# A change to a kernel

A Trainium2 kernel in Tile for eight cores. Each change is traced through the code before it is run; then its result is given, and at the end why.

## The inputs

From the reference program:

~~~python
kernel_name = 'mk_recurrent_d1_jaxref_r4_4f911b'
~~~

The reference program's inputs, by name, type and shape, before any split over the cores:

~~~text
L0_attn_X: bfloat16 [2, 2048, 512]
L0_attn_ln_g: bfloat16 [512]
L0_attn_ln_b: bfloat16 [512]
L0_attn_Wq: bfloat16 [512, 512]
L0_attn_bq: bfloat16 [512]
L0_attn_Wk: bfloat16 [512, 512]
L0_attn_bk: bfloat16 [512]
L0_attn_Wv: bfloat16 [512, 512]
L0_attn_bv: bfloat16 [512]
L0_attn_Wo: bfloat16 [512, 512]
L0_attn_bo: bfloat16 [512]
L0_ffn_w_fc: bfloat16 [1280, 512]
L0_ffn_w_proj: bfloat16 [512, 1280]
~~~

## The kernel

This version passes the check below.

~~~python
import math
import concourse.bass as bass
from concourse import mybir
from concourse.libnrt import TRN2_NUM_CORES_PER_NODE, PhysicalAddress
from concourse.masks import make_identity
from concourse.libnrt import get_dma_mask_from_physical, logical_to_physical_core_id
from concourse.kernels.custom_comms.operand import DstId, remote_transfer
AF = mybir.ActivationFunctionType
ALU = mybir.AluOpType
AX = mybir.AxisListType
F32 = mybir.dt.float32
BF16 = mybir.dt.bfloat16
PSUM = bass.MemoryType.PSUM
GROUP = [list(range(8))]
D = 512
H = 1280
EPS = 1e-5
SHIFT = 88.0
SHIFT0 = 60.0
DELTA = EPS * EPS / (1.0 + EPS)
RS_MIN = 1e-32
GUARD_ENG = mybir.ALL_ENGINES
NODE = TRN2_NUM_CORES_PER_NODE
PHASES = [
    (256, 512, [[0, 1], [2, 3], [4, 5], [6, 7], [9, 8], [10, 12, 11], [13, 14, 15]]),
    (128, 256, [[0, 1, 2, 3], [5, 4, 6, 7]]),
    (0, 128, [[1, 0, 2, 3]]),
]
def input_shard_spec():
    ax = ("core_b", "hbm")
    return {"L0_ffn_w_fc": (None, ax), "L0_ffn_w_proj": (ax, None)}
def _phys(lg, node_id_4):
    return logical_to_physical_core_id(lg, node_id_4, trn_type="TRN2")
def _phys_table():
    a = [_phys(i, 0) for i in range(NODE)]
    b = [_phys(i, 1) for i in range(NODE)]
    return a == b
def _arms(tc):
    same = _phys_table()
    return tc.SwitchCoreId([mybir.EngineType.Pool], n=NODE if same else 4 * NODE)
def _engines(ps, pds, per):
    masks = [get_dma_mask_from_physical(ps, pd) for pd in pds]
    taken, res = 0, [0] * len(pds)
    for i in sorted(range(len(pds)), key=lambda i: bin(masks[i]).count("1")):
        free = masks[i] & ~taken
        mine = [e for e in range(16) if free >> e & 1][:per]
        assert len(mine) == per
        res[i] = sum(1 << e for e in mine)
        taken |= res[i]
    return res
def _dst(pd):
    pa = PhysicalAddress.from_phys(pd)
    return DstId(rid=pa.rid, pnc=pa.pnc)
def kernel(tc, ins, outs):
    nc = tc.nc
    X = ins["L0_attn_X"]
    out = outs[0]
    pid = nc.partition_id()
    bb = pid // 4
    rr = pid % 4
    with (
        tc.manual_schedule(),
        tc.tile_pool(name="const", bufs=1) as cp,
        tc.tile_pool(name="big", bufs=1) as bp,
        tc.tile_pool(name="P", bufs=3) as Pp,
        tc.tile_pool(name="Pd", bufs=1) as Pd,
        tc.tile_pool(name="S", bufs=3, space=PSUM) as sp,
        tc.tile_pool(name="av", bufs=1, space=PSUM) as ap_,
        tc.tile_pool(name="misc", bufs=1, space=PSUM) as mp,
    ):
        pre_cm = tc.tile_pool(name="pre", bufs=1)
        pre = pre_cm.__enter__()
        xt = bp.tile([128, 4, D], BF16, name="xt")
        xv = X.rearrange("b (t p r) d -> p b r t d", r=4, p=128)
        for t in (0, 2):
            nc.sync.dma_start(
                out=xt[:, t : t + 2, :],
                in_=xv[:, bass.ds(bb, 1), bass.ds(rr, 1), t : t + 2, :].rearrange("p a c t d -> p (a c t) d"),
            )
        wk = pre.tile([128, 4, D], BF16, name="wk")
        wv = pre.tile([128, 4, D], BF16, name="wv")
        wq = pre.tile([128, 4, D], BF16, name="wq")
        wo = bp.tile([128, 4, D], BF16, name="wo")
        lng = cp.tile([128, 4], BF16, name="lng")
        lnb = cp.tile([128, 4], BF16, name="lnb")
        bq = cp.tile([128, 4], BF16, name="bq")
        bk = cp.tile([128, 4], BF16, name="bk")
        bvb = cp.tile([128, D], BF16, name="bvb")
        bob = cp.tile([128, D], BF16, name="bob")
        wfl = bp.tile([128, 2, 5, 128], BF16, name="wfl")
        wpl = bp.tile([128, 2, 128, 5], BF16, name="wpl")
        def wview(n):
            return ins[n].rearrange("(c p) n -> p c n", p=128)
        nc.sync.dma_start(out=wk[:], in_=wview("L0_attn_Wk"))
        nc.sync.dma_start(out=wv[:], in_=wview("L0_attn_Wv"))
        nc.sync.dma_start(out=bvb[:], in_=ins["L0_attn_bv"][:].partition_broadcast(128))
        nc.sync.dma_start(out=wq[:], in_=wview("L0_attn_Wq"))
        nc.sync.dma_start(out=wfl[:], in_=ins["L0_ffn_w_fc"].rearrange("(s p k) d -> p s k d", s=2, k=5))
        nc.sync.dma_start(
            out=wpl[:].rearrange("d s p k -> d (s p k)"), in_=ins["L0_ffn_w_proj"][:, :]
        )
        onesb = cp.tile([128, 512], BF16, name="onesb")
        nc.vector.memset(onesb[:], 1.0)
        warm = cp.tile([128, 1], F32, name="warm")
        nc.scalar.activation(warm[:], onesb[:, 0:1], AF.Sqrt)
        delta = cp.tile([128, 1], F32, name="delta")
        nc.vector.memset(delta[:], DELTA)
        ident = cp.tile([128, 128], BF16, name="ident")
        make_identity(nc, ident[:])
        with nc.allow_non_contiguous_dma(reason="small vectors"):
            for tl, n in ((lng, "L0_attn_ln_g"), (lnb, "L0_attn_ln_b"), (bk, "L0_attn_bk"), (bq, "L0_attn_bq")):
                nc.gpsimd.dma_start(out=tl[:], in_=ins[n].rearrange("(c p) -> p c", p=128))
        masks = cp.tile([128, 4, 32], BF16, name="masks")
        nc.gpsimd.memset(masks[:], 3.0e38)
        for rp in range(4):
            if rp > 0:
                nc.gpsimd.affine_select(
                    out=masks[32 * rp : 32 * rp + 32, 0:rp, :],
                    in_=masks[32 * rp : 32 * rp + 32, 0:rp, :],
                    pattern=[[0, rp], [1, 32]], compare_op=ALU.is_gt, fill=0.0, base=0, channel_multiplier=-1,
                )
            nc.gpsimd.affine_select(
                out=masks[32 * rp : 32 * rp + 32, rp:4, :],
                in_=masks[32 * rp : 32 * rp + 32, rp:4, :],
                pattern=[[0, 4 - rp], [1, 32]], compare_op=ALU.is_ge, fill=0.0, base=0, channel_multiplier=-1,
            )
        part = cp.tile([128, 2], F32, name="part")
        onesf = cp.tile([128, 128], F32, name="onesf")
        nc.gpsimd.memset(onesf[:], 1.0)
        nind = cp.tile([128, 128], BF16, name="nind")
        nc.gpsimd.memset(nind[:], 0.0)
        for h in range(4):
            nc.gpsimd.memset(nind[32 * h : 32 * h + 32, 32 * h : 32 * h + 32], -1.0)
        capr = cp.tile([128, 128], F32, name="capr")
        nc.gpsimd.memset(capr[:], 0.0)
        nc.gpsimd.memset(capr[:, 0:1], 1.0e30)
        nc.gpsimd.memset(capr[:, 1:2], 20.0)
        msk = cp.tile([128, 32], BF16, name="msk")
        XgT = pre.tile([128, 4, D], BF16, name="XgT")
        xnT = bp.tile([128, 4, D], BF16, name="xnT")
        xn = pre.tile([128, 4, D], BF16, name="xn")
        KS = pre.tile([128, 4, D], BF16, name="KS")
        VS = pre.tile([128, 4, 4, 4, 33], BF16, name="VS")
        QT = bp.tile([128, 4, D], BF16, name="QT")
        KA = bp.tile([128, 4, 4, D], BF16, name="KA")
        VA = bp.tile([128, 4, 4, 4, 4, 33], BF16, name="VA")
        nc.gpsimd.memset(VS[:].rearrange("p m t h d -> p (m t h) d")[:, :, 32:33], 1.0)
        gsm = cp.tile([128, 4], F32, name="gsm")
        lngf = cp.tile([128, 4], F32, name="lngf")
        lnbf = cp.tile([128, 4], F32, name="lnbf")
        bqf = cp.tile([128, 4], F32, name="bqf")
        bkf = cp.tile([128, 4], F32, name="bkf")
        wfS = bp.tile([128, 10, 128], BF16, name="wfS")
        wpS = bp.tile([128, 10, 128], BF16, name="wpS")
        tf = bp.tile([128, H], BF16, name="tf")
        tp_ = bp.tile([128, H], BF16, name="tp_")
        tg = bp.tile([128, H], BF16, name="tg")
        wfA = bp.tile([128, 4, 10, 128], BF16, name="wfA")
        wpA = bp.tile([128, 4, 10, 128], BF16, name="wpA")
        pall = cp.tile([128, 8, 2], F32, name="pall")
        mrow = cp.tile([128, 4, 128], BF16, name="mrow")
        wps = mp.tile([128, D], F32, name="wps", tag="m")
        def keep_warm(n):
            for _ in range(n):
                nc.tensor.matmul(wps[:], lhsT=onesb[:, 0:128], rhs=onesb[:], start=True, stop=True)
        keep_warm(20)
        st = cp.tile([128, 4, 6], F32, name="st")
        mv = cp.tile([128, 4, 2], F32, name="mv")
        t1 = cp.tile([128, 4], F32, name="t1")
        t2 = cp.tile([128, 4], F32, name="t2")
        aa = cp.tile([128, 4], F32, name="aa")
        nma = cp.tile([128, 4], F32, name="nma")
        def stats(t):
            nc.vector.bn_stats(out=st[:, t, :], in_=xt[:, t, :])
        def aggr(t):
            nc.vector.bn_aggr(out=mv[:, t, :], in_=st[:, t, :])
        def rstd(ts):
            nc.scalar.activation(aa[:, ts], mv[:, ts, 1], AF.Sqrt, bias=delta[:])
            nc.vector.reciprocal(aa[:, ts], aa[:, ts])
        def neg_ma(ts):
            nc.vector.scalar_tensor_tensor(
                out=nma[:, ts], in0=mv[:, ts, 0], scalar=-1.0, in1=aa[:, ts], op0=ALU.mult, op1=ALU.mult
            )
        def norm(t):
            nc.vector.tensor_scalar(
                out=xn[:, t, :], in0=xt[:, t, :], scalar1=mv[:, t, 0:1], scalar2=aa[:, t : t + 1],
                op0=ALU.subtract, op1=ALU.mult,
            )
        stats(0)
        stats(1)
        aggr(0)
        aggr(1)
        stats(2)
        rstd(slice(0, 2))
        neg_ma(slice(0, 2))
        nc.scalar.activation(xn[:, 0, :], xt[:, 0, :], AF.Identity, scale=aa[:, 0:1], bias=nma[:, 0:1])
        stats(3)
        aggr(2)
        aggr(3)
        nc.scalar.activation(aa[:, 2:4], mv[:, 2:4, 1], AF.Sqrt, bias=delta[:])
        norm(1)
        nc.vector.reciprocal(aa[:, 2:4], aa[:, 2:4])
        norm(2)
        norm(3)
        nc.scalar.activation(warm[:], onesb[:, 0:1], AF.Exp)
        tpa = sp.tile([128, 2, 512], BF16, name="S", tag="S")
        tpb = ap_.tile([128, 2, 512], BF16, name="av", tag="av")
        tps = [tpa[:, 0, :], tpa[:, 1, :], tpb[:, 0, :], tpb[:, 1, :]]
        for t in (0, 1, 2, 3):
            for c in (0, 2, 1, 3):
                nc.tensor.transpose(
                    tps[c][:, t * 128 : (t + 1) * 128], xn[:, t, c * 128 : (c + 1) * 128], ident[:]
                )
        keep_warm(2)
        nc.vector.tensor_scalar(
            out=lngf[:], in0=lng[:], scalar1=(1.0 + EPS) ** -0.5, scalar2=None, op0=ALU.mult
        )
        nc.vector.tensor_copy(lnbf[:], lnb[:])
        for c in range(4):
            pt = tps[c]
            if c < 2:
                nc.vector.tensor_scalar(
                    out=XgT[:, c, :], in0=pt, scalar1=lngf[:, c : c + 1], scalar2=lnbf[:, c : c + 1],
                    op0=ALU.mult, op1=ALU.add,
                )
            else:
                nc.scalar.activation(
                    XgT[:, c, :], pt, AF.Identity, scale=lngf[:, c : c + 1], bias=lnbf[:, c : c + 1]
                )
        nc.vector.tensor_copy(bkf[:], bk[:])
        nc.vector.tensor_copy(bqf[:], bq[:])
        for c in (2, 3, 0, 1):
            nc.scalar.copy(xnT[:, c, :], tps[c])
        nc.scalar.activation(
            tf[:, 0:640].rearrange("p (b d) -> p b d", d=64),
            wfl[:].rearrange("p s k d -> p (s k) d")[:, :, bass.ds(bb * 64, 64)], AF.Abs, accum_out=part[:, 0:1],
        )
        nc.scalar.activation(
            tp_[:, 0:640], wpl[:].rearrange("p s a k -> p (s a k)")[:, bass.ds(bb * 640, 640)], AF.Abs,
            accum_out=part[:, 1:2],
        )
        def k_proj(m, ps, act):
            for kc in (0, 2, 1, 3):
                nc.tensor.matmul(
                    ps, lhsT=wk[:, kc, m * 128 : (m + 1) * 128], rhs=XgT[:, kc, :],
                    start=(kc == 0), stop=(kc == 3),
                )
                yield 263
            if act:
                nc.scalar.activation(
                    KS[:, m, :].rearrange("p (q k) -> p k q", k=16), ps.rearrange("p (k q) -> p k q", q=32),
                    AF.Identity, bias=bkf[:, m : m + 1],
                )
            else:
                nc.vector.tensor_scalar(
                    out=KS[:, m, :].rearrange("p (q k) -> p k q", k=16),
                    in0=ps.rearrange("p (k q) -> p k q", q=32), scalar1=bkf[:, m : m + 1], scalar2=None, op0=ALU.add
                )
        def v_proj(m, ps):
            for t in range(4):
                for kc in range(4):
                    nc.tensor.matmul(
                        ps[:, 128 * t : 128 * t + 128], lhsT=XgT[:, kc, t * 128 : (t + 1) * 128],
                        rhs=wv[:, kc, 128 * m : 128 * m + 128], start=(kc == 0), stop=(kc == 3),
                    )
                    yield 66
            nc.vector.tensor_tensor(
                out=VS[:, m, :, :, 0:32], in0=ps.rearrange("p (t h d) -> p t h d", t=4, d=32),
                in1=bvb[:, 128 * m : 128 * m + 128].rearrange("p (h d) -> p h d", d=32).unsqueeze(1)
                .to_broadcast([128, 4, 4, 32]), op=ALU.add,
            )
        def q_proj(m, ps):
            for kc in range(4):
                nc.tensor.matmul(
                    ps, lhsT=wq[:, kc, m * 128 : (m + 1) * 128], rhs=XgT[:, kc, :],
                    start=(kc == 0), stop=(kc == 3),
                )
                yield 263
            nc.vector.tensor_scalar(
                out=QT[:, m, :], in0=ps, scalar1=bqf[:, m : m + 1], scalar2=1.0 / math.sqrt(32.0),
                op0=ALU.add, op1=ALU.mult,
            )
        pr_ = cp.tile([128, 4, 128], BF16, name="pr_")
        def send_kv(cc, m, k=True, v=True):
            for arm in _arms(tc):
                lg = arm.logical
                rank = lg % 4
                ps = arm.pa.phys
                pds = [_phys(lg - rank + i, arm.node_id_4) for i in range(4)]
                eng = _engines(ps, pds, 4)
                if k:
                    cc.remote_dma_fused([
                        remote_transfer(
                            dst_ids=[_dst(pd)], dma_engine_mask=e, remote_sem=cc.sems[m].sem,
                            src=KS[:, m, :], dst=KA[:, m, rank, :],
                        )
                        for pd, e in zip(pds, eng)
                    ])
                if not v:
                    continue
                cc.remote_dma_fused([
                    remote_transfer(
                        dst_ids=[_dst(pd)], dma_engine_mask=e, remote_sem=cc.sems[4 + m].sem,
                        src=VS[32 * a : 32 * a + 32, m].rearrange("p t h d -> p (t h d)"),
                        dst=VA[32 * rank : 32 * rank + 32, m, a].rearrange("p t h d -> p (t h d)"),
                    )
                    for pd, es in zip(pds, eng)
                    for a, e in enumerate(1 << n for n in range(16) if es >> n & 1)
                ])
            if k:
                cc.wait_inc(cc.sems[m], 16, acquire=[KA[:, m]])
            if v:
                cc.wait_inc(cc.sems[4 + m], 16, acquire=[VA[:, m]])
        END = -1.0
        def run(g):
            for _ in g:
                pass
        def wmisc(shape=[128, D], dt=F32):
            return mp.tile(shape, dt, name="mm", tag="m")
        mean = cp.tile([128, 2], F32, name="mean")
        thr = cp.tile([128, 2], F32, name="thr")
        nthr = cp.tile([128, 2], F32, name="nthr")
        def tern_gt(dst, src, c):
            nc.vector.tensor_scalar(out=dst[:], in0=src, scalar1=thr[:, c : c + 1], scalar2=None, op0=ALU.is_gt)
        def tern_lt(src, c):
            nc.vector.tensor_scalar(out=tg[:], in0=src, scalar1=nthr[:, c : c + 1], scalar2=None, op0=ALU.is_lt)
        def tern_sub(dst):
            nc.vector.tensor_tensor(out=dst[:], in0=dst[:], in1=tg[:], op=ALU.subtract)
        def mean_units(ptot):
            nc.tensor.matmul(ptot, lhsT=onesf[:], rhs=pall[:].rearrange("p r f -> p (r f)"), start=True, stop=True)
            nc.vector.tensor_reduce(out=mean[:], in_=ptot.rearrange("p (r f) -> p f r", f=2), op=ALU.add, axis=AX.X)
            nc.vector.tensor_scalar(
                out=mean[:], in0=mean[:], scalar1=1.0 / (H * D), scalar2=1e-5, op0=ALU.mult, op1=ALU.max
            )
            nc.vector.tensor_scalar(out=thr[:], in0=mean[:], scalar1=0.7, scalar2=None, op0=ALU.mult)
            nc.vector.tensor_scalar(out=nthr[:], in0=mean[:], scalar1=-0.7, scalar2=None, op0=ALU.mult)
        cc_cm = tc.collective(
            replica_groups=GROUP, alternate_barrier_sems=True,
            shared_outs=[KA[:], VA[:], pall[:], wfA[:], wpA[:]], sems=11,
        )
        cc = cc_cm.__enter__()
        tk0 = sp.tile([128, 2, 512], F32, name="S", tag="S")
        run(k_proj(0, tk0[:, 0, :], False))
        tv0 = sp.tile([128, 2, 512], F32, name="S", tag="S")
        run(v_proj(0, tv0[:, 0, :]))
        send_kv(cc, 0, v=False)
        send_kv(cc, 0, k=False)
        cc.remote_dma_broadcast_einops(pall[:], part[:], remote_sem=cc.sems[8], repeat="R p f -> S p R f")
        cc.wait_inc(cc.sems[8], 16, acquire=[pall[:]])
        tq = wmisc()
        run(q_proj(0, tq[:]))
        tk1 = ap_.tile([128, D], F32, name="av", tag="av")
        run(k_proj(1, tk1[:], True))
        tv1 = sp.tile([128, 2, 512], F32, name="S", tag="S")
        run(v_proj(1, tv1[:, 0, :]))
        send_kv(cc, 1)
        nc.vector.tensor_copy(msk[:], masks[:, bass.ds(rr, 1), :].rearrange("p a b -> p (a b)"))
        nc.vector.tensor_scalar(out=t1[:], in0=mv[:, :, 1], scalar1=DELTA, scalar2=None, op0=ALU.add)
        nc.vector.tensor_scalar(out=t2[:], in0=mv[:, :, 1], scalar1=EPS, scalar2=None, op0=ALU.add)
        nc.vector.reciprocal(t2[:], t2[:])
        nc.vector.tensor_tensor(out=t2[:], in0=t2[:], in1=t1[:], op=ALU.mult)
        steps = []
        for pi, (q0, q1, sl) in enumerate(PHASES):
            for m in range(4):
                for si, kbs in enumerate(sl):
                    pieces, runs, scol, pcol = [], [], 0, 0
                    for kb in kbs:
                        v0 = max(q0, 32 * kb)
                        j0 = v0 // 128
                        pad = v0 - 128 * j0
                        w = q1 - v0
                        if pad or not runs:
                            runs.append([scol, pcol + pad, 0])
                        pieces.append((kb, v0, w, scol, pcol, pad, j0))
                        runs[-1][2] += w
                        scol += w
                        pcol += pad + w
                    steps.append(dict(pi=pi, q0=q0, q1=q1, m=m, si=si, last=si == len(sl) - 1,
                                      first=si == 0, pieces=pieces, runs=runs, scol=scol, pcol=pcol,
                                      pads=tuple((p[4], p[5]) for p in pieces if p[5])))
        pad_tiles = {}
        def ptile(s):
            if not s["pads"]:
                return Pp.tile([128, 4, 512], BF16, name="P", tag="P")
            key = (s["pads"], s["pcol"], s["m"] % 2)
            if key not in pad_tiles:
                nm = "Pd%d" % len(pad_tiles)
                tl = Pd.tile([128, 4, s["pcol"]], BF16, name=nm, tag=nm, bufs=1)
                for pc, pad in s["pads"]:
                    nc.gpsimd.memset(tl[:, :, pc : pc + pad], 0.0)
                pad_tiles[key] = tl
            return pad_tiles[key]
        for s in steps:
            if s["pads"]:
                ptile(s)
        AVn = bp.tile([128, 4, D], BF16, name="AVn")
        rs = cp.tile([128, 4, 16], F32, name="rs")
        rc = cp.tile([128, 4, 16], F32, name="rc")
        L = {}
        def open_late():
            pre_cm.__exit__(None, None, None)
            L["cm"] = tc.tile_pool(name="late", bufs=1, reuse_waits="tile")
            late = L["late"] = L["cm"].__enter__()
            L["hT"] = late.tile([128, 10, D], BF16, name="hT")
            L["gt"] = late.tile([128, 4, D], F32, name="gt")
            L["avT"] = late.tile([128, 4, 4, 128], BF16, name="avT")
            L["res"] = late.tile([128, 4, D], BF16, name="res")
            L["rbuf"] = late.tile([128, 7, 4, D], BF16, name="rbuf")
        def send_w(src, dst, sem):
            for arm in _arms(tc):
                lg = arm.logical
                rank = lg % 4
                ps = arm.pa.phys
                pds = [_phys(lg - rank + i, arm.node_id_4) for i in range(4)]
                eng = _engines(ps, pds, 4)
                cc.remote_dma_fused([
                    remote_transfer(
                        dst_ids=[_dst(pd)], dma_engine_mask=e, remote_sem=cc.sems[sem].sem,
                        src=src[:].rearrange("p b h -> p (b h)"), dst=dst[:, rank].rearrange("p b h -> p (b h)"),
                    )
                    for pd, e in zip(pds, eng)
                ])
            cc.wait_inc(cc.sems[sem], 16, acquire=[dst[:]])
        def turn(blocks):
            pw = wmisc([128, 8, 128], BF16)
            for n, (src, _, _) in enumerate(blocks):
                nc.tensor.transpose(pw[:, n, :], src, ident[:])
                yield 66
            n0 = 0
            while n0 < len(blocks):
                n1 = n0
                while n1 < len(blocks) and blocks[n1][1] is blocks[n0][1]:
                    n1 += 1
                b0 = blocks[n0][2]
                nc.vector.tensor_copy(blocks[n0][1][:, b0 : b0 + n1 - n0, :], pw[:, n0:n1, :])
                n0 = n1
        def early_units():
            wf_ = wfl[:].rearrange("p s k d -> p (s k d)")
            wp_ = wpl[:].rearrange("d s p k -> d (s p k)")
            tpv = tp_[:].rearrange("d (s p k) -> d s k p", s=2, k=5)
            blocks = [(tf[:, 128 * b : 128 * b + 128], wfS, b) for b in range(10)]
            blocks += [(tpv[:, b // 5, b % 5, :], wpS, b) for b in range(10)]
            yield from q_proj(1, wmisc()[:])
            yield END
            yield from k_proj(2, wmisc()[:], False)
            send_kv(cc, 2, v=False)
            yield END
            mean_units(wmisc([128, 16])[:])
            yield from v_proj(2, wmisc()[:])
            send_kv(cc, 2, k=False)
            tern_gt(tf, wf_, 0)
            tern_lt(wf_, 0)
            tern_sub(tf)
            yield END
            yield from k_proj(3, wmisc()[:], False)
            send_kv(cc, 3, v=False)
            tern_gt(tp_, wp_, 1)
            tern_lt(wp_, 1)
            tern_sub(tp_)
            yield END
            yield from turn(blocks[:8])
            yield END
            yield from turn(blocks[8:16])
            send_w(wfS, wfA, 9)
            yield END
            yield from turn(blocks[16:])
            send_w(wpS, wpA, 10)
            yield END
            yield from v_proj(3, wmisc()[:])
            send_kv(cc, 3, k=False)
            yield END
            yield from q_proj(2, wmisc()[:])
            yield END
            yield from q_proj(3, wmisc()[:])
            nc.vector.tensor_tensor(
                out=pr_[:].rearrange("p m (k q) -> p m k q", q=32),
                in0=QT[:, :, 0:128].rearrange("p m (k q) -> p m k q", q=32),
                in1=KS[:].rearrange("p m (q k) -> p m k q", k=16)[:, :, 0:4, :], op=ALU.mult,
            )
            nc.vector.tensor_scalar(
                out=gsm[:], in0=t2[:], scalar1=mean[:, 0:1], scalar2=mean[:, 0:1], op0=ALU.mult, op1=ALU.mult
            )
            nc.vector.tensor_scalar(
                out=gsm[:], in0=gsm[:], scalar1=mean[:, 1:2], scalar2=0.5, op0=ALU.mult, op1=ALU.mult
            )
            yield END
            ps = wmisc()
            for m in range(4):
                nc.tensor.matmul(ps[:, 128 * m : 128 * m + 128], lhsT=nind[:], rhs=pr_[:, m, :], start=True, stop=True)
            nc.vector.tensor_tensor(
                out=mrow[:], in0=ps[:].rearrange("p (m t) -> p m t", m=4),
                in1=capr[:].unsqueeze(1).to_broadcast([128, 4, 128]), op=ALU.min,
            )
            nc.vector.memset(bob[0:1, 0:1], 0.0)
            nc.sync.dma_start(out=bob[:], in_=ins["L0_attn_bo"][:].partition_broadcast(128))
            nc.sync.dma_start(out=wo[:], in_=wview("L0_attn_Wo"))
            yield 220
            yield END
            cc_cm.__exit__(None, None, None)
            open_late()
        def open_results():
            L["cc_cm"] = tc.collective(
                replica_groups=GROUP, alternate_barrier_sems=True, shared_outs=[L["rbuf"][:]], sems=3
            )
            L["cc"] = L["cc_cm"].__enter__()
        def up_unit(b):
            hT = L["hT"]
            ph = wmisc()
            for c in range(4):
                nc.tensor.matmul(ph[:], lhsT=wfA[:, c, b, :], rhs=xnT[:, c, :], start=(c == 0), stop=(c == 3))
                yield 263
            rl = L["late"].tile([128, D], BF16, name="rl", tag="rl", bufs=2)
            nc.vector.tensor_scalar(out=rl[:], in0=ph[:], scalar1=0.0, scalar2=None, op0=ALU.max)
            nc.gpsimd.tensor_tensor(out=hT[:, b, :], in0=rl[:], in1=rl[:], op=ALU.mult)
            if b == 9:
                for r7 in range(7):
                    nc.gpsimd.memset(L["rbuf"][:, r7].bitcast(F32), 0.0)
                open_results()
            yield END
        gates = []
        def gate_tail():
            while gates:
                t, z = gates.pop()
                late, gt = L["late"], L["gt"]
                th = late.tile([128, D], F32, name="th", tag="th")
                nc.scalar.activation(th[:], z[:], AF.Tanh)
                nc.vector.scalar_tensor_tensor(
                    out=gt[:, t, :], in0=th[:], scalar=1.0, in1=z[:], op0=ALU.add, op1=ALU.mult
                )
                if t < 2:
                    continue
                gb = late.tile([128, D], F32, name="gb", tag="gb")
                nc.gpsimd.tensor_tensor(out=gb[:], in0=gt[:, t, :], in1=bob[:], op=ALU.mult)
                nc.gpsimd.tensor_tensor(out=xt[:, t, :], in0=gb[:], in1=xt[:, t, :], op=ALU.add)
        def down_unit(t):
            gate_tail()
            py = wmisc()
            for k in range(10):
                nc.tensor.matmul(
                    py[:], lhsT=L["hT"][:, k, t * 128 : (t + 1) * 128], rhs=wpA[:, :, k, :],
                    start=(k == 0), stop=(k == 9),
                )
                yield 263
            z = L["late"].tile([128, D], F32, name="z", tag="z")
            nc.vector.tensor_scalar(out=z[:], in0=py[:], scalar1=gsm[:, t : t + 1], scalar2=None, op0=ALU.mult)
            gates.append((t, z))
            yield END
        def down_tail():
            late, gt = L["late"], L["gt"]
            py = sp.tile([128, D], F32, name="S", tag="S")
            for k in range(10):
                nc.tensor.matmul(
                    py[:], lhsT=L["hT"][:, k, 0:128], rhs=wpA[:, :, k, :], start=(k == 0), stop=(k == 9)
                )
            th = late.tile([128, D], F32, name="th", tag="th")
            z = late.tile([128, D], F32, name="z", tag="z")
            nc.scalar.activation(th[:], py[:], AF.Tanh, scale=gsm[:, 0:1])
            nc.scalar.activation(z[:], py[:], AF.Identity, scale=gsm[:, 0:1])
            return th, z
        def add_bo(po):
            nc.tensor.matmul(po[:], lhsT=onesb[0:1, 0:128], rhs=bob[0:1, :], start=True, stop=False)
        def out_units(q0, q1, ph):
            late, gt, avT, res = (L[k] for k in ("late", "gt", "avT", "res"))
            t0, t1_ = q0 // 128, q1 // 128
            pa = wmisc([128, 2, 4, 128], BF16)
            for t in range(t0, t1_):
                for m in range(4):
                    nc.tensor.transpose(pa[:, t - t0, m, :], AVn[:, t, m * 128 : (m + 1) * 128], ident[:])
                    yield 66
            nc.vector.tensor_copy(avT[:, t0:t1_, :, :], pa[:, 0 : t1_ - t0])
            yield END
            gate_tail()
            for t in range(t0, t1_):
                po = wmisc()
                if t < 2:
                    add_bo(po)
                for m in range(4):
                    nc.tensor.matmul(
                        po[:], lhsT=avT[:, t, m, :], rhs=wo[:, m, :], start=(m == 0 and t > 1), stop=(m == 3)
                    )
                    yield 263
                u = late.tile([128, D], BF16, name="u", tag="u")
                nc.vector.tensor_tensor(out=u[:], in0=po[:], in1=gt[:, t, :], op=ALU.mult)
                nc.vector.tensor_tensor(out=res[:, t, :], in0=u[:], in1=xt[:, t, :], op=ALU.add)
                yield END
            L["done"] = t0
        def send_out(q0, q1, ph):
            res, rbuf, cc = (L[k] for k in ("res", "rbuf", "cc"))
            t0, t1_ = q0 // 128, q1 // 128
            for arm in _arms(tc):
                lg = arm.logical
                rank = lg % 8
                if rank == 0:
                    cc.wait_entry_barrier(synchronizes=[])
                    cc.wait_inc(cc.sems[ph], 7 * 8, acquire=[rbuf[:, :, t0:t1_, :]])
                else:
                    ps = arm.pa.phys
                    pd = _phys(lg - rank, arm.node_id_4)
                    (e,) = _engines(ps, [pd], 8)
                    cc.remote_dma_fused([
                        remote_transfer(
                            dst_ids=[_dst(pd)], dma_engine_mask=e, remote_sem=cc.sems[ph].sem,
                            src=res[:, t0:t1_, :].rearrange("p t d -> p (t d)"),
                            dst=rbuf[:, rank - 1, t0:t1_, :].rearrange("p t d -> p (t d)"),
                        )
                    ])
            ov = out.rearrange("b (t p r) d -> p b r t d", r=4, p=128)
            nc.sync.dma_start(out=ov[:, 0, 0, t0:t1_, :], in_=res[:, t0:t1_, :])
            for s in range(1, 8):
                nc.sync.dma_start(out=ov[:, s // 4, s % 4, t0:t1_, :], in_=rbuf[:, s - 1, t0:t1_, :])
        def emit_scores(s):
            s["P"] = ptile(s)
            b0 = s["pi"] == 2
            prs = [sp.tile([128, 2, 512], F32, name="S", tag="S") for _ in range(2)]
            for (kb, v0, w, sc, pc, pad, j0) in s["pieces"]:
                if b0:
                    for h in range(4):
                        nc.tensor.matmul(
                            prs[h // 2][:, h % 2, sc : sc + w], lhsT=onesb[32 * h : 32 * h + 1, 0:128],
                            rhs=mrow[32 * h : 32 * h + 1, s["m"], v0 : v0 + w],
                            start=True, stop=False, skip_group_check=True,
                        )
                for h in range(4):
                    nc.tensor.matmul(
                        prs[h // 2][:, h % 2, sc : sc + w],
                        lhsT=KAf[32 * h : 32 * h + 32, s["m"], bass.ds(kb, 128, step=16)],
                        rhs=QT[32 * h : 32 * h + 32, s["m"], v0 : v0 + w],
                        start=not b0, stop=True, skip_group_check=True,
                    )
            for hp in range(2):
                for (sc, pc, w) in s["runs"]:
                    nc.scalar.activation(
                        s["P"][:, 2 * hp : 2 * hp + 2, pc : pc + w], prs[hp][:, :, sc : sc + w], AF.Exp,
                        bias=-SHIFT0 if b0 else -SHIFT,
                    )
        def emit_masks(s):
            for (kb, v0, w, sc, pc, pad, j0) in s["pieces"]:
                if 32 * kb >= s["q0"]:
                    nc.vector.tensor_tensor(
                        out=s["P"][:, :, pc + pad : pc + pad + 32], in0=s["P"][:, :, pc + pad : pc + pad + 32],
                        in1=msk[:].unsqueeze(1).to_broadcast([128, 4, 32]), op=ALU.min,
                    )
        KAf = KA[:].rearrange("p m r i -> p m (r i)")
        state = {}
        VAh = VA[:]
        QD = nc.dram_tensor("qd", [512, 512], BF16)
        KD = nc.dram_tensor("kd", [512, 2048], BF16)
        def emit_av(s):
            nq = (s["q1"] - s["q0"]) // 128
            t0 = s["q0"] // 128
            if s["first"]:
                state["avt"] = ap_.tile([128, 512], F32, name="av", tag="av")
                state["av"] = state["avt"][:, 0 : nq * 132].rearrange("p (j h d) -> p j h d", j=nq, h=4)
                state["start"] = True
            av = state["av"]
            np_ = len(s["pieces"])
            for pn, (kb, v0, w, sc, pc, pad, j0) in enumerate(s["pieces"]):
                for j in range(j0, s["q1"] // 128):
                    off = pc + 128 * (j - j0)
                    for h in range(4):
                        nc.tensor.matmul(
                            av[:, j - t0, h, :], lhsT=s["P"][:, h, off : off + 128],
                            rhs=VA[:, s["m"], kb % 4, kb // 4, h, :],
                            start=state["start"], stop=(s["last"] and pn == np_ - 1),
                            skip_group_check=True,
                        )
                        state["start"] = False
            if s["last"]:
                m = s["m"]
                rsv = rs[:, t0 : t0 + nq, 4 * m : 4 * m + 4]
                rcv = rc[:, t0 : t0 + nq, 4 * m : 4 * m + 4]
                nc.vector.tensor_copy(rsv, av[:, :, :, 32])
                nc.vector.reciprocal(rcv, rsv)
                nc.vector.tensor_tensor(
                    out=AVn[:, t0 : t0 + nq, 128 * m : 128 * m + 128].rearrange("p j (h d) -> p j h d", d=32),
                    in0=av[:, :, :, 0:32], in1=rcv.unsqueeze(3).to_broadcast([128, nq, 4, 32]), op=ALU.mult,
                )
        def flag_rows(t0, t1_):
            n = (t1_ - t0) * 16
            ok = cp.tile([128, 48], F32, name="ok", tag="ok")
            bad = cp.tile([128, 1], F32, name="bad", tag="bad")
            nc.vector.tensor_tensor(
                out=ok[:, 0:n], in0=rs[:, t0:t1_, :].rearrange("p t h -> p (t h)"),
                in1=rc[:, t0:t1_, :].rearrange("p t h -> p (t h)"), op=ALU.min,
            )
            nc.vector.tensor_scalar(
                out=ok[:, 0:n], in0=ok[:, 0:n], scalar1=RS_MIN, scalar2=None, op0=ALU.is_lt, op1=ALU.add,
                accum_out=bad[:],
            )
            L["bad"] = bad
        def flag_sum():
            flg = L["flg"] = cp.tile([1, 1], F32, name="flg", tag="flg")
            pf = state["avt"][0:1, 500:501]
            nc.tensor.matmul(pf, lhsT=L["bad"][:], rhs=onesf[:, 0:1], start=True, stop=True)
            nc.vector.tensor_copy(flg[:], pf)
        def fallback(t0, t1_, o0):
            flg = L["flg"]
            reg = nc.values_load(flg[0:1, 0:1].bitcast(mybir.dt.int32), engines=GUARD_ENG,
                                 skip_runtime_bounds_check_because="only compared with zero")
            with tc.If(reg != 0):
                wa = wfA[:].rearrange("p r b h -> p (r b h)")
                mk = wa[:, 1536:2048].rearrange("p (a r q) -> p a r q", a=4, r=4)
                vs = wa[:, 3584:4112].rearrange("p (k d) -> p k d", k=16)
                Pf = Pp.tile([128, 4, 512], BF16, name="P", tag="P")
                PT = Pp.tile([128, 16, 128], BF16, name="P", tag="P")
                KQ = Pp.tile([128, 2048], BF16, name="P", tag="P")
                mx = cp.tile([128, 4], F32, name="mx", tag="mx")
                nm = cp.tile([128, 1], F32, name="nm", tag="nm")
                rcj = cp.tile([128, 1], F32, name="rcj", tag="rcj")
                pm = sp.tile([32, 128], BF16, name="S", tag="S")
                nc.tensor.transpose(pm[:], msk[:], ident[:])
                nc.vector.memset(wa[:, 0:1536], 3.0e38)
                nc.vector.memset(wa[:, 1536:3584], -3.0e38)
                for a in range(4):
                    nc.vector.tensor_scalar(
                        out=mk[32 * a : 32 * a + 32, a, :, :].rearrange("p r q -> p (r q)"), in0=pm[:],
                        scalar1=1.5e38, scalar2=2.0, op0=ALU.subtract, op1=ALU.mult,
                    )
                    if a:
                        nc.vector.memset(mk[32 * a : 32 * a + 32, 0:a], 3.0e38)
                nc.sync.dma_start(out=QD[:].rearrange("(m p) i -> p m i", p=128), in_=QT[:])
                nc.sync.dma_start(
                    out=KD[:].rearrange("(m p) i -> p m i", p=128), in_=KA[:].rearrange("p m r i -> p m (r i)")
                )
                with tc.For_i(16 * t0, 16 * t1_) as jj:
                    tj = jj // 16
                    hj = jj % 16
                    nc.sync.dma_start(
                        out=tf[0:32, 0:128],
                        in_=QD[bass.ds(32 * hj, 32), bass.ds(128 * tj, 128)],
                    )
                    nc.sync.dma_start(out=KQ[0:32, :], in_=KD[bass.ds(32 * hj, 32), :])
                    nc.vector.tensor_copy(
                        vs, VAh[:, bass.ds(hj // 4, 1), :, :, bass.ds(hj % 4, 1), :]
                        .rearrange("p m a t h d -> p (m h) t a d")[:, 0],
                    )
                    ss = [sp.tile([128, 2, 512], F32, name="S", tag="S") for _ in range(2)]
                    kv = KQ[0:32, :].rearrange("p (r q k) -> p k r q", r=4, k=16)
                    for c in range(4):
                        nc.tensor.matmul(
                            ss[c // 2][:, c % 2, :], lhsT=tf[0:32, 0:128], rhs=kv[:, 4 * c : 4 * c + 4],
                            start=True, stop=True,
                        )
                    for i in range(2):
                        nc.vector.tensor_tensor(
                            out=ss[i][:].rearrange("p b k -> p (b k)"), in0=ss[i][:].rearrange("p b k -> p (b k)"),
                            in1=wa[:, bass.ds(1536 + 1024 * i - 512 * tj, 1024)], op=ALU.min,
                        )
                        nc.vector.tensor_reduce(
                            out=mx[:, i : i + 1], in_=ss[i][:].rearrange("p b k -> p (b k)"), op=ALU.max, axis=AX.X,
                        )
                    nc.vector.tensor_tensor(out=nm[:], in0=mx[:, 0:1], in1=mx[:, 1:2], op=ALU.max)
                    nc.vector.tensor_scalar(out=nm[:], in0=nm[:], scalar1=-1.0, scalar2=None, op0=ALU.mult)
                    for i in range(2):
                        nc.scalar.activation(Pf[:, 2 * i : 2 * i + 2, :], ss[i][:], AF.Exp, bias=nm[:])
                    pt = sp.tile([128, 16, 128], BF16, name="S", tag="S")
                    for kb in range(16):
                        nc.tensor.transpose(
                            pt[:, kb, :], Pf[:, kb // 4, 128 * (kb % 4) : 128 * (kb % 4) + 128], ident[:]
                        )
                    nc.vector.tensor_copy(PT[:], pt[:])
                    pa = sp.tile([128, 33], F32, name="S", tag="S")
                    for kb in range(16):
                        nc.tensor.matmul(
                            pa[:], lhsT=PT[:, kb, :], rhs=vs[:, kb, :], start=(kb == 0), stop=(kb == 15)
                        )
                    nc.vector.reciprocal(rcj[:], pa[:, 32:33])
                    nc.vector.tensor_scalar(
                        out=AVn[:].rearrange("p t d -> p (t d)")[:, bass.ds(32 * jj, 32)], in0=pa[:, 0:32],
                        scalar1=rcj[:], scalar2=None, op0=ALU.mult,
                    )
                for t in range(o0, t1_):
                    po = sp.tile([128, D], F32, name="S", tag="S")
                    pb = sp.tile([128, 4, 128], BF16, name="S", tag="S")
                    for m in range(4):
                        nc.tensor.transpose(pb[:, m, :], AVn[:, t, m * 128 : (m + 1) * 128], ident[:])
                    nc.vector.tensor_copy(L["avT"][:, t], pb[:])
                    if t < 2:
                        add_bo(po)
                    for m in range(4):
                        nc.tensor.matmul(
                            po[:], lhsT=L["avT"][:, t, m, :], rhs=wo[:, m, :], start=(m == 0 and t > 1), stop=(m == 3)
                        )
                    nc.vector.tensor_tensor(out=L["gt"][:, t, :], in0=po[:], in1=L["gt"][:, t, :], op=ALU.mult)
                    nc.vector.tensor_tensor(out=L["res"][:, t, :], in0=L["gt"][:, t, :], in1=xt[:, t, :], op=ALU.add)
        queue = [early_units] + [lambda b=b: up_unit(b) for b in range(10)]
        queue += [lambda t=t: down_unit(t) for t in (2, 3, 1)]
        cur = [None]
        credit = [0.0]
        def next_cost():
            while True:
                if cur[0] is None:
                    if not queue:
                        return None
                    cur[0] = queue.pop(0)()
                c = next(cur[0], None)
                if c is not None:
                    return c
                cur[0] = None
        def do_misc(ns):
            credit[0] += ns
            while credit[0] > 0:
                c = next_cost()
                if c is None:
                    credit[0] = 0.0
                    return
                print("MISC", state.get("n"), c, len(queue), round(credit[0]))
                if c == END:
                    credit[0] = min(credit[0], 0.0)
                    return
                credit[0] -= c
        def drain_misc():
            while next_cost() is not None:
                pass
        EXTRA = 300
        nA = 28
        nB = 36
        emit_scores(steps[0])
        for n, s in enumerate(steps):
            if n == nB + 1:
                flag_sum()
            state["n"] = n
            if n >= 1:
                emit_av(steps[n - 1])
            nx = steps[min(n + 1, len(steps) - 1)]
            if n + 1 < len(steps):
                emit_scores(nx)
            emit_masks(s)
            if n == nA:
                queue.insert(max(len(queue) - 1, 0), lambda: out_units(256, 512, 0))
            if n == nB:
                flag_rows(1, 4)
            if n == nB + 1:
                fallback(1, 4, 2)
                assert L["done"] == 2
                send_out(256, 512, 0)
                queue.append(lambda: out_units(128, 256, 1))
            t_act = sum(2 * (2 * r[2] / 1.2 + 51) for r in nx["runs"])
            t_pe = 216 + sum(p[2] for p in nx["pieces"]) / 2.4 * (2 if nx["pi"] == 2 else 1)
            t_pe += 25 * 4 * sum((s["q1"] - 128 * p[6]) // 128 for p in s["pieces"])
            do_misc(t_act - t_pe + EXTRA)
        drain_misc()
        assert L["done"] == 1
        avT = L["avT"]
        pa = sp.tile([128, 4, 128], BF16, name="S", tag="S")
        for m in range(3):
            nc.tensor.transpose(pa[:, m, :], AVn[:, 0, m * 128 : (m + 1) * 128], ident[:])
        nc.vector.tensor_copy(avT[:, 0, 0:3, :], pa[:, 0:3, :])
        send_out(128, 256, 1)
        th, z = down_tail()
        emit_av(steps[-1])
        po = sp.tile([128, D], F32, name="S", tag="S")
        add_bo(po)
        for m in range(3):
            nc.tensor.matmul(po[:], lhsT=avT[:, 0, m, :], rhs=wo[:, m, :], start=False, stop=False)
        pb = wmisc([128, 128], BF16)
        nc.tensor.transpose(pb[:], AVn[:, 0, 384:512], ident[:])
        nc.vector.tensor_copy(avT[:, 0, 3, :], pb[:])
        nc.tensor.matmul(po[:], lhsT=avT[:, 0, 3, :], rhs=wo[:, 3, :], start=False, stop=True)
        nc.vector.scalar_tensor_tensor(
            out=L["gt"][:, 0, :], in0=th[:], scalar=1.0, in1=z[:], op0=ALU.add, op1=ALU.mult
        )
        flag_rows(0, 1)
        flag_sum()
        u = L["late"].tile([128, D], BF16, name="u", tag="u")
        nc.vector.tensor_tensor(out=u[:], in0=po[:], in1=L["gt"][:, 0, :], op=ALU.mult)
        nc.vector.tensor_tensor(out=L["res"][:, 0, :], in0=u[:], in1=xt[:, 0, :], op=ALU.add)
        fallback(0, 1, 0)
        send_out(0, 128, 2)
        L["cc_cm"].__exit__(None, None, None)
        L["cm"].__exit__(None, None, None)
~~~

## The check

Each version is built for the chip and then run in the instruction-level simulator with its race detector on. The run must end, and the outputs must be finite and agree with the reference within bounds. A version can fail by a data race, a semaphore race, a deadlock, NaN or inf, wrong values, a read of memory that it has not written, or a refusal by the build. The simulator fills memory that was never written with NaN and refuses most reads of bytes that still belong to an earlier tile. Tile gives a tile its slot at its first write; tiles of one tag take their slots in the order in which the code first writes them, while other ready work may be reordered; a deadlock over slots is found when the kernel is built. The race detector takes semaphore waits and drains, with what follows from them, as order. Queue order serves between TensorE's matmuls and transposes, except in the row-tile case below; on another engine it does not order a compute instruction's write after an earlier compute instruction's read, whatever the distance. It also counts as data races, when nothing orders them, two engines on one PSUM bank and 32-partition quadrant, reads included; two matmuls from different row tiles of one tiling mode into one bank and quadrant; and two Pool instructions in which different Q7 cores both read or both write the same 16 partitions, the cores being counted from each operand's start partition. A wait on an engine's compute instruction covers its earlier compute instructions. Most reads of SBUF or PSUM bytes last written under another tensor's name are refused, padding included.

## Change 1, to the kernel above

~~~diff
--- before.py
+++ after.py
@@ -518,12 +518,16 @@
                 open_results()
             yield END
         gates = []
-        def gate_tail():
+        def gate_act():
+            for g in gates:
+                if g[2] is None:
+                    g[2] = L["late"].tile([128, D], F32, name="th", tag="th")
+                    nc.scalar.activation(g[2][:], g[1][:], AF.Tanh)
+        def gate_dve():
+            gate_act()
             while gates:
-                t, z = gates.pop()
+                t, z, th = gates.pop()
                 late, gt = L["late"], L["gt"]
-                th = late.tile([128, D], F32, name="th", tag="th")
-                nc.scalar.activation(th[:], z[:], AF.Tanh)
                 nc.vector.scalar_tensor_tensor(
                     out=gt[:, t, :], in0=th[:], scalar=1.0, in1=z[:], op0=ALU.add, op1=ALU.mult
                 )
@@ -533,9 +537,11 @@
                 nc.gpsimd.tensor_tensor(out=gb[:], in0=gt[:, t, :], in1=bob[:], op=ALU.mult)
                 nc.gpsimd.tensor_tensor(out=xt[:, t, :], in0=gb[:], in1=xt[:, t, :], op=ALU.add)
         def down_unit(t):
-            gate_tail()
+            gate_act()
             py = wmisc()
             for k in range(10):
+                if k == 6:
+                    gate_dve()
                 nc.tensor.matmul(
                     py[:], lhsT=L["hT"][:, k, t * 128 : (t + 1) * 128], rhs=wpA[:, :, k, :],
                     start=(k == 0), stop=(k == 9),
@@ -543,7 +549,7 @@
                 yield 263
             z = L["late"].tile([128, D], F32, name="z", tag="z")
             nc.vector.tensor_scalar(out=z[:], in0=py[:], scalar1=gsm[:, t : t + 1], scalar2=None, op0=ALU.mult)
-            gates.append((t, z))
+            gates.append([t, z, None])
             yield END
         def down_tail():
             late, gt = L["late"], L["gt"]
@@ -562,6 +568,7 @@
         def out_units(q0, q1, ph):
             late, gt, avT, res = (L[k] for k in ("late", "gt", "avT", "res"))
             t0, t1_ = q0 // 128, q1 // 128
+            gate_act()
             pa = wmisc([128, 2, 4, 128], BF16)
             for t in range(t0, t1_):
                 for m in range(4):
@@ -569,7 +576,7 @@
                     yield 66
             nc.vector.tensor_copy(avT[:, t0:t1_, :, :], pa[:, 0 : t1_ - t0])
             yield END
-            gate_tail()
+            gate_dve()
             for t in range(t0, t1_):
                 po = wmisc()
                 if t < 2:
@@ -582,8 +589,9 @@
                 u = late.tile([128, D], BF16, name="u", tag="u")
                 nc.vector.tensor_tensor(out=u[:], in0=po[:], in1=gt[:, t, :], op=ALU.mult)
                 nc.vector.tensor_tensor(out=res[:, t, :], in0=u[:], in1=xt[:, t, :], op=ALU.add)
+                if t == t1_ - 1:
+                    L["done"] = t0
                 yield END
-            L["done"] = t0
         def send_out(q0, q1, ph):
             res, rbuf, cc = (L[k] for k in ("res", "rbuf", "cc"))
             t0, t1_ = q0 // 128, q1 // 128
@@ -817,7 +825,7 @@
         nB = 36
         emit_scores(steps[0])
         for n, s in enumerate(steps):
-            if n == nB + 1:
+            if n in (nA + 1, nB + 1):
                 flag_sum()
             state["n"] = n
             if n >= 1:
@@ -828,12 +836,15 @@
             emit_masks(s)
             if n == nA:
                 queue.insert(max(len(queue) - 1, 0), lambda: out_units(256, 512, 0))
+                flag_rows(2, 4)
+            if n == nA + 7:
+                assert L["done"] == 2
+                fallback(2, 4, 2)
+                send_out(256, 512, 0)
             if n == nB:
-                flag_rows(1, 4)
+                flag_rows(1, 2)
             if n == nB + 1:
-                fallback(1, 4, 2)
-                assert L["done"] == 2
-                send_out(256, 512, 0)
+                fallback(1, 2, 2)
                 queue.append(lambda: out_units(128, 256, 1))
             t_act = sum(2 * (2 * r[2] / 1.2 + 51) for r in nx["runs"])
             t_pe = 216 + sum(p[2] for p in nx["pieces"]) / 2.4 * (2 if nx["pi"] == 2 else 1)
~~~

### Trace

1. Hunks in order.
 - `gate_tail` splits into `gate_act` (takes the `th` slot, ACT tanh) and `gate_dve` (DVE product, Pool work on `gb` and `xt`).
 - `down_unit` calls `gate_act` first and `gate_dve` at k == 6. A gate entry is now a list `[t, z, None]`.
 - `out_units` calls `gate_act` before its transposes and `gate_dve` after them. `L["done"]` is set before the last `yield END`.
 - `flag_sum` also runs at n = 29, and `flag_rows(2, 4)` at n = 28.
 - At n = 35 come the assert, `fallback(2, 4, 2)` and `send_out(256, 512, 0)`.
 - At n = 36 `flag_rows(1, 2)`, at n = 37 `fallback(1, 2, 2)`.

2. Step numbers. Phase 0 has 4 x 7 = 28 steps (0..27), phase 1 has 8 (28..35), phase 2 has 4 (36..39). At n = 28 `emit_av(steps[27])` closes m = 3 of phase 0, so `rs` and `rc` for t = 2, 3 hold all 16 columns before `flag_rows(2, 4)` reads them. At n = 36 `emit_av(steps[35])` completes t = 1 before `flag_rows(1, 2)`. No column is read unwritten.

3. Does the assert at n = 35 hold at build time? Credits per `do_misc`:
 - Phase 0, si 0..2: 1808.7 - 429.3 - 400 + 300 = 1279. Then si 3: 1186, si 4: 1288, si 5: 946 - 296 - 500 + 300 = 450, si 6: 1379.
 - Phase 1: 923 at even n, 1279 at odd n.
 - Early units: n = 0 q1, 1 k2, 2 v2, 3 k3 (1186 - 1052 > 0), 4 first turn, 5 seven transposes (-12), 6 its end, 7 third turn, 8 v3, 9 q2, 10 q3, 11 mrow.
 - Up units: n = 12 two matmuls of up 0 (-76), 13 its end, 14..18 up 1..5, 19 half of up 6, 20 its end, 21, 22, 23 up 7, 8, 9.
 - Down 2: n = 24 five matmuls (-129), 25 five (-156), 26 z and END. Down 3: n = 27 six (-199).

4. Continuing at n = 28. The queue is `[down 1]` with down 3 current, so `insert(max(1 - 1, 0), ...)` puts `out_units` ahead of down 1. Credit 724 gives three matmuls (-65). n = 29: the tenth, z, END. n = 30: eight transposes, 528 of 923, then the `avT` copy and END. n = 31: t = 2, 1052 of 1279, END. n = 32: t = 3, four matmuls (-129). n = 33: `res` is written, `L["done"] = 2`, END. The assert two steps later finds 2, and `res[:, 2:4]` is written before `send_out` names it.

5. Gate order. Down 2 ends at n = 26 with one entry. Down 3 starts with `gate_act`: `th` is taken and tanh reads z. At k == 6 (n = 28, after six matmuls at n = 27) `gate_dve` reads `th` and z and pops the entry. Only afterwards does down 3 write a new z. `out_units` takes `th` for t = 3 and releases it at n = 31. Down 1 starts at n = 34 with an empty list; its entry is served by `out_units(128, 256, 1)`. `down_tail` takes both tags after the drain. Never more than one entry is pending, so no slot wait points forward in program order.

6. Could tanh or the Pool work race? `z` goes DVE to ACT, `th` ACT to DVE, `gt` DVE to Pool, all through tiles Tile follows. The Pool operands start at partition 0, so each Q7 core keeps its own 16 partitions. `bob` is loaded in the early units, long before.

7. `flag_sum` at n = 29 writes `state["avt"][0:1, 500:501]`. The tile is that of step 27; the phase 0 view uses columns 0..263, and its accumulation has ended. The Trainium skill on PSUM says a first matmul clears bits of the bank's written quadrants, not data; here that is quadrant 0 of a finished bank. The evacuating DVE reads and this write share one tile, so they are serialized. Next, `emit_av(28)` takes a fresh `av` tile, whose first matmul has `start` true over 128 partitions and clears all four quadrants.

8. Which P slots are live at n = 35? `fallback` takes three tiles of tag "P" with `bufs=3`. Step 34 is an unpadded step, but `emit_av(steps[34])` runs earlier in the same trip. Step 35, slice `[5, 4, 6, 7]`, and step 36, slice `[1, 0, 2, 3]`, have pads and live in `Pd`. All three slots can be released; no slot cycle.

9. PSUM across the new If. The `av` accumulation of m = 3, phase 1, is open (step 34 done, 35 pending), and down 1's `py` has four of ten matmuls. Was that so before? At the old place, n = 37, both were closed, so this is new. `fallback` allocates PSUM only from `sp`, tag "S": `pm`, `ss`, `pt`, `pa`, `po`, `pb`. The banks of `av` and `m` are other banks, and the first-matmul clear is per bank, so both partial sums and their bits survive, taken branch or not. The score tiles of step 36 are read by the emitted `Exp`s, which frees their slots.

10. Scratch of the earlier fallback. `wfA` is overwritten; its last reader, up 9, was at n = 23. `tf` is last read by the turns at n = 4..6. `xt` and `gt` for t = 2, 3 are final at n = 31. `mk` and the offsets 1536 + 1024 i - 512 tj for tj = 2, 3 range from 0 to 1536 and stay inside the memset area.

11. The second fallback has `range(2, 2)`, so it repairs only `AVn` of t = 1. `out_units(128, 256, 1)` is appended after it and transposes that row later. The two flags together cover the rows of the old `flag_rows(1, 4)`.

12. `flg`, `bad` and `ok` are reused three times with one slot each. `flg` of n = 29 is loaded at n = 35 and rewritten at n = 37; the new tile waits for the loads. `ok` of 48 columns holds 32, 16 and 16. No space is added.

13. `send_out` at n = 35: `rbuf` is zeroed and the collective opened at up 9, n = 23. Rank 0's Pool waits for 7 x 8 = 56 from peers, none of which waits on rank 0 after the entry. Each phase keeps its own semaphore and `rbuf` slice, and the order 0, 1, 2 stays. One more If stands between sends 0 and 1; its cost in registers cannot be read from the printed lines.

14. Weighing. The riskiest new access is the If at n = 35 amid two open accumulations. It closes on `sp.tile(...)` being the only PSUM source in `fallback`, and on steps 35 and 36 having pads. The assert is met by n = 33. The forecast is a pass; the remainder is builder limits on a third guarded loop.

Verdict before the run: it passes the check (chance of passing: 87 in 100).

### Result

The version passed the check.

## Why change 1 passed

A near version deadlocked:

~~~text
concourse.bass_interp.DeadlockException: Deadlock detected!
Tile P_7025 (needed by I-7022, BassTileConditionalBlock from kernel.py::708) is waiting for a slot of tag 'P' (without tag= or offset=, a tile's tag is its name) of pool 'P' (bufs=3); only 1 of that tag's slots is held (by P_6944), but this control-flow block can't start until as many are free as its body uses.
If the tiles on a line above must be live at the same time, raise bufs= for their tag or give some of them another tag.
Core 0, ins I-7134, BassTileSwitchBlock from kernel.py::598 deadlocked waiting for instruction I-7133, InstTensorTensor from kernel.py::793 to complete in instruction I-7134
[cut]
~~~

From that version to this one:

~~~diff
--- before.py
+++ after.py
@@ -838,5 +838,5 @@
                 queue.insert(max(len(queue) - 1, 0), lambda: out_units(256, 512, 0))
                 flag_rows(2, 4)
-            if n == nA + 6:
+            if n == nA + 7:
                 assert L["done"] == 2
                 fallback(2, 4, 2)
~~~

The easiest place to break was the new `fallback(2, 4, 2)`. Its block under `with tc.If(reg != 0):` first writes three tiles of tag "P" (`Pf`, `PT`, `KQ`), and the pool has `bufs=3`. By the message, the block "can't start until as many are free as its body uses". That rule comes from the message. So no score tile of tag "P" may still await a reader emitted after the If.

At n = 35 (`n == nA + 7`) this holds. `emit_av(steps[n - 1])` has already emitted step 34's reads. Step 35, slice `[5, 4, 6, 7]`, and step 36, slice `[1, 0, 2, 3]`, have pads, so `ptile` gives them `Pd` tiles.

With `n == nA + 6` the block stands at n = 34. Step 34, slice `[0, 1, 2, 3]` from q0 = 128, has no pad and holds a "P" slot; its reader `emit_av(steps[34])` comes only at n = 35, after the If. The message shows exactly one held slot, by P_6944, likely that tile. The If waits for the slot, and the slot's release waits behind the If. `L["done"]` is already 2 at n = 33, so the assert could not catch it.

On a chip. No chip run of this version is shown, and a pass in the simulator leaves that open.

The trace in hindsight. Step 8 decided it: it asked which "P" slots are live at n = 35 and closed on `emit_av(steps[34])` plus the pads of steps 35 and 36, the very point where the near version deadlocked. Recounting steps 3 and 4 gives the same credits up to n = 34, and `L["done"]` = 2 at n = 33. Step 3 is wrong only at n = 35, where "1279 at odd n" fails: `nx` is then step 36 of phase 2, and the credit is 1372.7 - 482.7 - 400 + 300 = 790. The `fallback` of that trip comes before its `do_misc`, so nothing that the trace concludes rests on it.

Step 13 is false: "Rank 0's Pool waits for 7 x 8 = 56". The count 56 is right, but `cc.wait_inc` here has no `block_collective=True`, so it executes nothing and holds no engine. Later accesses of the `rbuf` slice wait for it, such as the output DMAs.

Step 13 also left the register cost of the extra If open, as unprinted; the pass settles that this version builds, as it does the doubt about a third guarded loop in step 14.

To carry over. When a conditional block that takes all the slots of a tag is moved in a software-pipelined loop under `tc.manual_schedule()` without `engines=`, list the tiles of that tag written before it whose last reader is emitted after it; even one keeps the block from starting.
